# A change to a kernel

A Trainium2 kernel in raw Bass. Each change is traced through the code before it is run; then its result is given, and at the end why.

## The inputs

The reference program's inputs, by name, type and shape:

~~~text
x: float32 [3125, 256]
src: int32 [53125]
dst: int32 [53125]
edge_attr_10: float32 [53125, 10]
edge_attr_4: float32 [53125, 4]
L0_gnn_Wq: float32 [256, 256]
L0_gnn_bq: float32 [256]
L0_gnn_Wk: float32 [256, 256]
L0_gnn_bk: float32 [256]
L0_gnn_Wv: float32 [256, 256]
L0_gnn_bv: float32 [256]
L0_gnn_Ws: float32 [256, 256]
L0_gnn_bs: float32 [256]
L0_mix_Wqkv: float32 [1536, 256]
L0_mix_Wout: float32 [256, 512]
L0_mix_bout: float32 [256]
L0_ffn_gate_w: float32 [256, 8]
L0_ffn_gate_b: float32 [8]
L0_ffn_w1: float32 [8, 256, 1024]
L0_ffn_b1: float32 [8, 1024]
L0_ffn_w2: float32 [8, 1024, 256]
L0_ffn_b2: float32 [8, 256]
L1_gnn_w_00_0: float32 [64, 64]
L1_gnn_w_11_0: float32 [64, 64]
L1_gnn_w_01_1: float32 [64, 64]
L1_gnn_w_10_1: float32 [64, 64]
L1_gnn_fc_w1: float32 [10, 64]
L1_gnn_fc_w2: float32 [64, 1]
L1_mix_Wq: float32 [256, 256]
L1_mix_bq: float32 [256]
L1_mix_Wk: float32 [256, 256]
L1_mix_bk: float32 [256]
L1_mix_Wv: float32 [256, 256]
L1_mix_bv: float32 [256]
L1_mix_Wfc: float32 [256, 256]
L1_mix_bfc: float32 [256]
L1_ffn_W_gat: float32 [256, 16]
L1_ffn_att_src: float32 [4, 4]
L1_ffn_att_dst: float32 [4, 4]
L1_ffn_b_gat: float32 [16]
L1_ffn_ln_gamma: float32 [16]
L1_ffn_ln_beta: float32 [16]
L1_ffn_W1: float32 [4, 256, 512]
L1_ffn_b1: float32 [4, 512]
L1_ffn_W2: float32 [4, 512, 256]
L1_ffn_b2: float32 [4, 256]
L1_ffn_edge_index: int32 [2, 32768]
~~~

## The kernel

This version passes the check below. Parts that the changes do not touch are left out, as marked.

~~~python
import itertools
from contextlib import ExitStack
import concourse.bass as bass
from concourse import mybir
from concourse.bass import ds
F32 = mybir.dt.float32
I32 = mybir.dt.int32
BF = mybir.dt.bfloat16
ALU = mybir.AluOpType
ACT = mybir.ActivationFunctionType
AX = mybir.AxisListType
P = 128
N = 3125
D = 256
NB = (N + P - 1) // P
# ... lines 16 to 21 left out
NONODE = NPAD
E1 = 53125
C1 = (E1 + P - 1) // P
U = 8
# ... lines 26 to 28 left out
EG = 32768
CG = EG // P
C2 = (CG + NB + U - 1) // U * U
T2 = C2 + NB - 1
# ... lines 33 to 123 left out
class Steps:
    def __init__(self, nc, s, k, name, pairs, chunks, groups, e):
        self.nc, self.k, self.pairs, self.chunks, self.groups, self.e = nc, k, pairs, chunks, groups, e
# ... lines 127 to 152 left out
    def load(self, sp):
        sp.dma_start(self.last_i[:, :], self.pairs[P:self.chunks * P + 1:P, 0:1].rearrange("c b -> b c"),
# ... lines 155 to 172 left out
    def store_flags(self, sp):
        e = self.e
        if e.flags_tab is not None:
            sp.wait_ge(self.flagged, 2)
            for j, x in enumerate((self.starts, self.ends)):
# ... lines 178 to 184 left out
    def flip(self, pe):
        pe.wait_ge(self.cmp_done, 2)
        for j, x in enumerate((self.rel_t, self.from_node)):
# ... lines 188 to 190 left out
    def gather(self, pool):
        windows = self.pairs.rearrange("a b -> (a b)").rearrange("(c w) -> c w", w=2 * P)
# ... lines 193 to 255 left out
    def settle_rows(self, dve):
        v, c, e, groups = self.nc.vector, self.c, self.e, self.groups
        dve.wait_ge(self.flipped, 2)
        for j, x in enumerate((e.rel, e.src)):
# ... lines 260 to 273 left out
def segment_softmax(nc, k, name, groups, heads, score, valid, starts, ends, scale, x1, xnT):
    J = groups * heads // 4
    with Scope(nc) as s:
# ... lines 277 to 292 left out
        with nc.Block(no_gpsimd_drain=True) as block:
# ... lines 294 to 334 left out
            def _(dve):
# ... lines 336 to 358 left out
                for way, (out, flags, data) in enumerate(((f, starts, x), (b, ends, f))):
# ... lines 360 to 425 left out
class Loads:
    def __init__(self, nc, s, k, pj, a):
# ... lines 428 to 433 left out
        loads = [(pj.Wqkv[:, :, j * D:(j + 1) * D], a["L0_gnn_" + w].rearrange("(c p) f -> p c f", p=P))
                 for j, w in enumerate(("Wq", "Wk", "Wv"))]
        loads += [(k.Ws[:, :, :], a["L0_gnn_Ws"].rearrange("(c p) f -> p c f", p=P))]
        loads += [(pj.bias_qkv[:, j * D:(j + 1) * D], a["L0_gnn_" + w].rearrange("(a f) -> a f", a=1))
                  for j, w in enumerate(("bq", "bk", "bv"))]
# ... lines 439 to 446 left out
        loads += [(self.fc[t][:, :, :], a["L1_mix_" + w].rearrange("(j p) c -> p j c", p=P)) for t, w in enumerate(("Wk", "Wv", "Wfc"))]
        loads += [(k.bias1[:, j * D:(j + 1) * D], a["L1_mix_" + w].rearrange("(a f) -> a f", a=1))
                  for j, w in enumerate(("bk", "bv", "bfc"))]
# ... lines 450 to 452 left out
        with nc.Block(no_gpsimd_drain=True) as block:
# ... lines 454 to 461 left out
            def _(act):
                for to, of in loads:
                    act.dma_start(to, of, allow_slow_non_contiguous=True).then_inc(got_w, 16)
                for j, w in enumerate(("att_src", "att_dst")):
                    act.dma_start(k.gat_rows[:, j * 16:(j + 1) * 16],
                                 a["L1_ffn_" + w].rearrange("h e -> (h e)").rearrange("(a f) -> a f", a=1)).then_inc(got_w, 16)
                for j, w in enumerate(("b_gat", "ln_gamma", "ln_beta")):
# ... lines 469 to 473 left out
def turn_weights(nc, k, pj, ld, stats):
    with Scope(nc) as s:
# ... lines 476 to 481 left out
        with nc.Block(no_gpsimd_drain=True) as block:
            @block.tensor
            def _(pe):
                pe.wait_ge(ld.got_w, ld.count)
                for j, (x, _y) in enumerate(jobs):
# ... lines 487 to 490 left out
            def _(dve):
# ... lines 492 to 495 left out
                for j, (_x, y) in enumerate(jobs):
# ... lines 497 to 504 left out
def project0(nc, k, pj, q_parts, kv_tab, pairs, e):
    PER = 5
    LASTT = NB // B5 - 1
    with Scope(nc) as s:
# ... lines 509 to 531 left out
        steps = Steps(nc, s, k, "s1_", pairs, C1, G1, e)
        K8 = MH // 2
        with nc.Block(no_gpsimd_drain=True) as block:
# ... lines 535 to 644 left out
            def _(dve):
# ... lines 646 to 664 left out
                def turn(i, first=False, last=False):
                    c = Chain(dve, chain, i * (PER * B5))
                    for j in range(B5):
                        b = i * B5 + j
                        if not first:
# ... lines 670 to 705 left out
                turn(0, first=True)
# ... lines 707 to 757 left out
def attention(nc, k, e, q_parts, kv_tab, acc):
# ... lines 759 to 764 left out
    with Scope(nc) as s:
# ... lines 766 to 806 left out
        with nc.Block(no_gpsimd_drain=True) as block:
# ... lines 808 to 853 left out
            def _(act):
# ... lines 855 to 868 left out
                def first(j):
# ... lines 870 to 892 left out
                for j in range(batches):
# ... lines 894 to 897 left out
                    for x, hh in enumerate(halves_of(j)):
                        act.wait_ge(got[hh % RING], 16 * Q4 * (hh // RING + 1))
                        a(kv[:, slot(hh), 2 * D:W + D], below[:, x * Q4:(x + 1) * Q4, :], ACT.Exp, scale=SCALE).then_inc(exped, 1)
                    first(j + 1)
# ... lines 902 to 1220 left out
def experts0(nc, k, a, x0, buf, out_buf, pairs, pair, place_i):
# ... lines 1222 to 1224 left out
    with Scope(nc) as s:
# ... lines 1226 to 1236 left out
        scatter = Scatter(s, "x0_sc_", SORT_SCATTER, RETURN_SCATTER)
        NL = 4 + len(TC)
        with nc.Block(no_gpsimd_drain=True) as block:
            @block.sync
            def _(sp):
                for i in range(0, NE // 2):
                    for j in range(2):
                        e = i * 2 + j
                        sp.wait_ge(used, e + 1)
                        for c, (o, n) in enumerate(TC):
# ... lines 1247 to 1262 left out
            def _(pool):
                scatter.run(nc, k, pool, pairs, pair, place_i, pace=pace)
            @block.tensor
            def _(pe):
                pe.sem_inc(used, 2)
                def turn_rows(i, e, j):
                    pe.wait_ge(got[j], i * (16 * NL) + 16 * NL)
                    pe.wait_ge(kept, e + 1)
                    for c in range(KC):
                        for q, (o, n) in enumerate(TC):
                            ins = nc.tensor.transpose(ps_t[c][:, o:o + n], rows[0:n, j, q, c * P:(c + 1) * P], k.ident[0:n, 0:n])
                    ins.then_inc(turned, 1)
                def expert(i, j, last=False):
# ... lines 1276 to 1286 left out
                    for q, (o, n) in enumerate(TC):
# ... lines 1288 to 1301 left out
            def _(act):
                act.sem_inc(h_kept, 2)
                for i in range(0, NE // 2):
                    for j in range(2):
# ... lines 1306 to 1310 left out
                        for q, (o, n) in enumerate(TC):
# ... lines 1312 to 1315 left out
            def _(dve):
# ... lines 1317 to 1323 left out
                def turn(i, first=False, last=False):
                    for j in range(2):
# ... lines 1326 to 1328 left out
                        if not first:
                            dve.wait_ge(out[j], i * (16 * len(TC)))
                        for q, (o, n) in enumerate(TC):
# ... lines 1332 to 1334 left out
                turn(0, first=True)
# ... lines 1336 to 1338 left out
def return0(nc, k, out_buf, slot_i, factor, ef, angular, stats, pairs, pair, place_i, x0):
    with Scope(nc) as s:
# ... lines 1341 to 1348 left out
        scatter = Scatter(s, "re_sc_", RETURN_SCATTER, GRAM_SCATTER)
        with nc.Block(no_gpsimd_drain=True) as block:
# ... lines 1351 to 1365 left out
            def _(pool):
# ... lines 1367 to 1373 left out
                scatter.run(nc, k, pool, pairs, pair, place_i)
# ... lines 1375 to 1400 left out
RETURN_SCATTER = C2 // U - 8
GRAM_SCATTER = RETURN_SCATTER + 2
MIX_SCATTER = GRAM_SCATTER + 4
def sort_and_route(nc, k, edge_index, pairs, pair, place_i, buf, slot_i, factor, ef, x0):
    turns = C2 // U
    HP = 9
    assert turns % 2 == 0 and turns % HP == 0
    src_v = edge_index[0:1, :].rearrange("a (p c) -> (a p) c", p=P)
    dst_v = edge_index[1:2, :].rearrange("a (p c) -> (a p) c", p=P)
    with Scope(nc) as s:
        work = ef.h[:, :, :].rearrange("p a q -> p (a q)").bitcast(BF)
        assert 2 * ef.h.shape[1] * ef.h.shape[2] == 4 * U * P
        early = [x[:, :, :].rearrange("p a q -> p (a q)").bitcast(BF).rearrange("p (i u d) -> p i u d", u=U, d=P)
                 for x in (ef.rad_space, ef.emb_space)]
        LENT = early[0].shape[1]
        lo_t = work[:, 0:2 * U * P].rearrange("p (h u d) -> p h u d", h=2, u=U)
        same = work[:, 2 * U * P:4 * U * P].rearrange("p (h u d) -> p h u d", h=2, u=U)
        given = work[:, 0:4 * CG].bitcast(I32).rearrange("p (a c) -> p a c", a=2)
        digit_i = work[:, 0:4 * C2].bitcast(I32).rearrange("p (a c) -> p a c", a=2)
        loop = s.sb("so_loop", [P, 2, NB])
        digit = s.sb("so_digit", [P, 2, C2], BF)
        count_h = s.sb("so_count_h", [P, P], BF)
        later = x0.space
        assert later.shape[1] == C2 // U - 2 * LENT
        def lo(i):
            return early[i // LENT][:, i % LENT] if i < 2 * LENT else later[:, i - 2 * LENT]
        hi = s.sb("so_hi", [P, C2, NH], BF)
        upto = s.sb("so_upto", [P, C2, NH])
        not_before = s.sb("so_not_before", [P, P])
        flag = s.sb("so_flag", [P, NH, 2 * U])
        last = s.sb("so_last", [P, NH, 2 * U])
        slots = s.sb("so_slots", [P, NH, 2 * U])
        tot = s.sb("so_tot", [P, 3, NH])
        slot_base = flag.rearrange("p n s -> p (n s)").rearrange("p (s n) -> p s n", n=NH)
        start = s.sb("so_start", [P, 2, U, NH])
        part = s.sb("so_part", [P, 2, U, 2, NH], BF)
        pick = last.rearrange("p n s -> p (n s)").rearrange("p (u a n) -> p u a n", u=U, a=2)
        place = s.sb("so_place", [P, U])
        scatter = Scatter(s, "so_sc_", 0, SORT_SCATTER)
        spare = work[:, 2 * U * P:4 * U * P].bitcast(F32).rearrange("p (x d) -> p x d", d=D)
        xn, xT = spare[:, 0:2], spare[:, 2:4].rearrange("p x (c t) -> p x c t", t=P)
        scratch = work.bitcast(F32)
        rt = scratch[:, 0:6 * NB * NE].rearrange("p (x b e) -> p x b e", x=6, e=NE)
        rr = scratch[:, 6 * NB * NE:6 * NB * NE + 10 * NB].rearrange("p (x b) -> p x b", b=NB)
        S = [P, NB, NE]
        XR = 4
        sent_rows = s.sb("r0_rows", [P, XR, D])
        edge = sent_rows[0:1, 2:4, :].rearrange("p x d -> p (x d)").bitcast(I32).rearrange("p (a q b) -> p a q b", a=2, b=2)
        logits = s.sb("r0_logits", [P, NB, NE])
        bias = s.sb("r0_bias", [P, NE])
        send_i = s.sb("r0_send", [P, NB], I32)
        per_part = SLOTS * D // P
        run = next(x for x in range(512, 0, -1) if per_part % x == 0)
        ps_s = [s.ps(f"so_s{h}", [P, U, P]) for h in range(2)]
        ps_t = [s.ps(f"so_t{q}", [P, U // 2, P]) for q in range(2)]
        ps_g = [s.ps(f"so_g{h}", [P, 512]) for h in range(2)]
        ps_c = [ps_s[h].rearrange("p u d -> p (u d)")[:, 0:U * NH] for h in range(2)]
        ps_b = ps_t[0].rearrange("p u d -> p (u d)")[:, 0:2 * NH].rearrange("p (a n) -> p a n", a=2)
        got, iotas, chain, cleared, high, hot, counted, kept, tabled, summed, based = (
            s.sem("so_" + q) for q in ("got", "iotas", "chain", "cleared", "high", "hot", "counted", "kept", "tabled", "summed", "based"))
        turned, lowered, alike, ordered, begun, rounded, split, found, picked, ended, placed = (
            s.sem("so_" + q) for q in ("turned", "lowered", "alike", "ordered", "begun", "rounded", "split", "found", "picked", "ended",
                                       "placed"))
        sought, reduced = (s.sem("so_" + q) for q in ("sought", "reduced"))
        normed, turned_x, kept_x, done, taken, spread = (
            s.sem("r0_" + q) for q in ("normed", "turned", "kept", "done", "taken", "spread"))
        asked, exped, chosen, ranked, routed, zeroed, emptied, ready = (
            s.sem("r0_" + q) for q in ("asked", "exped", "chosen", "ranked", "routed", "zeroed", "emptied", "ready"))
        gone = [s.sem(f"r0_gone{x}") for x in range(XR)]
        ps_in, ps_all = (ps_t[q].rearrange("p u d -> p (u d)")[:, 0:NB * NE] for q in range(2))
        def looked(h):
            return ps_g[h][:, 0:2 * U * NH].rearrange("p (u a n) -> p u a n", u=U, a=2)
        with nc.Block(no_gpsimd_drain=True) as block:
            @block.sync
            def _(sp):
                sp.dma_start(given[:, 0, :], dst_v).then_inc(got, 16)
                sp.dma_start(given[:, 1, :], src_v).then_inc(got, 16)
                sp.wait_ge(zeroed, 1)
                sp.dma_start(buf[0:SLOTS, :].rearrange("s d -> (s d)").rearrange("(p m r) -> p m r", p=P, r=run),
                             wide(sent_rows[:, 0:2, :].rearrange("p x d -> p (x d)")[:, 0:run].unsqueeze(1),
                                  [P, per_part // run, run])).then_inc(emptied, 16)
# ... lines 1482 to 1488 stand in the diff
                ef.load(sp, 0, ef.AHEAD)
                per = KC * FE * 2 // (U * P)
                for load, first in ((x0.load1, 2 * LENT), (x0.load2, 2 * LENT + 2 * per)):
                    for e in range(2):
                        sp.wait_ge(turned, 2 * (first + (e + 1) * per))
                        load(sp, e)
            @block.gpsimd
            def _(pool):
                nc.gpsimd.memset(edge[:, 0], -1).then_inc(iotas, 1)
                nc.gpsimd.memset(edge[:, 1], NONODE).then_inc(iotas, 1)
                nc.gpsimd.memset(flag[:, :, 1:2 * U], 1.0).then_inc(cleared, 1)
                nc.gpsimd.memset(flag[:, :, 0:1], 0.0).then_inc(cleared, 1)
                pool.wait_ge(iotas, 2)
                pool.wait_ge(cleared, 2)
                pool.wait_ge(routed, 1)
                pool.wait_ge(emptied, 16)
                columns = scatter.turns * U
                def upto_turn(i):
                    return i if i <= NB else NB + (i - NB) * (columns - NB) // (turns - NB)
                for i in range(turns):
                    if i < NB:
                        n = P if i < NB - 1 else LAST
                        pool.wait_ge(ready, i + 1)
                        nc.gpsimd.indirect_dma_start(
                            out=buf, out_offset=bass.IndirectOffsetOnAxis(ap=send_i[0:n, i:i + 1], axis=0),
                            in_=sent_rows[0:n, i % XR, :], in_offset=None).then_inc(gone[i % XR], 16)
                    for c in range(upto_turn(i), upto_turn(i + 1)):
                        if c >= 2 * U and c % U == 0:
                            pool.wait_ge(scatter.sent[c // U % 2], 16 * U * (c // U // 2))
                        pool.wait_ge(placed, max(c // U + 1, i))
                        scatter.one(nc, pairs, pair, place_i, c // U, c)
                for h in range(2):
                    pool.wait_ge(scatter.sent[h], 16 * U * (scatter.turns // 2))
                for x in range(XR):
                    pool.wait_ge(gone[x], 16 * ((NB - 1 - x) // XR + 1))
            @block.tensor
            def _(pe):
                def turn_block(b):
                    pe.wait_ge(normed, b + 1)
                    if b >= 2:
                        pe.wait_ge(kept_x, b - 1)
                    for x in range(KC):
                        ins = nc.tensor.transpose(ps_t[b % 2][:, x, :], xn[:, b % 2, x * P:(x + 1) * P], k.ident[:, :])
                    ins.then_inc(turned_x, 1)
                def score_block(b):
                    pe.wait_ge(kept_x, b + 1)
                    if b >= 2:
                        pe.wait_ge(taken, b - 1)
                    for x in range(KC):
                        ins = nc.tensor.matmul(ps_g[b % 2][:, 0:NE], xT[:, b % 2, x, :], k.gate[:, x, :], start=(x == 0), stop=(x == KC - 1))
                    ins.then_inc(done, 1)
                nc.tensor.matmul(ps_g[0][:, 0:NE], k.ones[0:1, :], k.gate_b[:, :], start=True, stop=True).then_inc(spread, 1)
                pe.wait_ge(spread, 2)
                for i in range(turns):
                    pe.wait_ge(high, i // HP + 1)
                    pe.wait_ge(hot, i + 1)
                    if i >= 2:
                        pe.wait_ge(kept, i - 1)
                    for u in range(U):
                        c = i * U + u
                        ins = nc.tensor.matmul(ps_c[i % 2][:, u * NH:(u + 1) * NH], lo(i)[:, u, :], hi[:, c, :],
                                               start=(i < 2 and u == 0), stop=False,
                                               skip_group_check=True)
                    ins.then_inc(counted, 1)
                    if i < NB:
                        turn_block(i)
                    if 2 <= i < NB + 2:
                        score_block(i - 2)
                pe.wait_ge(chosen, 1)
                rhs = rt[:, 3].rearrange("p b e -> p (b e)")
                nc.tensor.matmul(ps_in, k.upper[:, :], rhs, start=True, stop=True)
                nc.tensor.matmul(ps_all, k.ones[:, :], rhs, start=True, stop=True).then_inc(ranked, 1)
                def turn_low(i, q):
                    if i >= 1:
                        pe.wait_ge(lowered, 2 * i - 1 + q)
                    for x in range(U // 2):
                        ins = nc.tensor.matmul(ps_t[q][:, x, :], lo(i)[:, q * (U // 2) + x, :], k.ident_h[:, :], start=True, stop=True)
                    ins.then_inc(turned, 1)
                def compare(i, q):
                    h = i % 2
                    pe.wait_ge(lowered, 2 * i + 1 + q)
                    if i >= 2:
                        pe.wait_ge(ordered, i - 1)
                    for x in range(U // 2):
                        u = q * (U // 2) + x
                        ins = nc.tensor.matmul(ps_s[h][:, u, :], lo_t[:, h, u, :], lo_t[:, h, u, :], start=True, stop=True)
                    ins.then_inc(alike, 1)
                def look(i, q):
                    h = i % 2
                    pe.wait_ge(split, i + 1)
                    if i >= 2:
                        pe.wait_ge(picked, i - 1)
                    for x in range(U // 2):
                        u = q * (U // 2) + x
                        ins = nc.tensor.matmul(looked(h)[:, u, :, :].rearrange("p a n -> p (a n)"), lo_t[:, h, u, :],
                                               part[:, h, u, :, :].rearrange("p a n -> p (a n)"), start=(u == 0), stop=False, skip_group_check=True)
                    ins.then_inc(sought, 1)
                def rank(i):
                    h = i % 2
                    pe.wait_ge(ordered, i + 1)
                    for u in range(U):
                        ins = nc.tensor.matmul(looked(h)[:, u, 1, :], same[:, h, u, :], hi[:, i * U + u, :], start=False, stop=True,
                                               skip_group_check=True)
                    ins.then_inc(found, 1)
                pe.wait_ge(tabled, 1)
                nc.tensor.matmul(ps_b[:, 0, :], k.upper[:, :], tot[:, 0], start=True, stop=True)
                nc.tensor.matmul(ps_b[:, 1, :], k.ones[:, :], tot[:, 0], start=True, stop=True).then_inc(summed, 1)
                pe.wait_ge(based, 1)
                turn_low(0, 0)
                turn_low(0, 1)
                pe.wait_ge(kept, turns)
                for i in range(turns):
                    for q in range(2):
                        compare(i, q)
                        look(i, q)
                        if i + 1 < turns:
                            turn_low(i + 1, q)
                    if i >= 1:
                        rank(i - 1)
                rank(turns - 1)
            @block.scalar
            def _(act):
                for i in range(turns):
                    if i < NB:
                        if i >= 2:
                            act.wait_ge(turned_x, i - 1)
                        normed_block(nc, k, act, i, xn[:, i % 2, :], normed)
                    if 1 <= i <= NB:
                        act.wait_ge(turned_x, i)
                        if i >= 3:
                            act.wait_ge(done, i - 2)
                        nc.scalar.activation(xT[:, (i - 1) % 2], ps_t[(i - 1) % 2][:, 0:KC, :], ACT.Copy).then_inc(kept_x, 1)
                    act.wait_ge(counted, i + 1)
                    nc.scalar.activation(upto[:, i * U:(i + 1) * U, :].rearrange("p u n -> p (u n)"), ps_c[i % 2], ACT.Copy).then_inc(kept, 1)
                act.wait_ge(asked, 1)
                nc.scalar.activation(rt[:, 1], rt[:, 0], ACT.Exp).then_inc(exped, 1)
                def row(b):
                    if b >= NB:
                        return
                    if b >= XR:
                        act.wait_ge(gone[b % XR], 16 * (b // XR))
                    normed_block(nc, k, act, b, sent_rows[:, b % XR, :], ready)
                act.wait_ge(emptied, 16)
                act.wait_ge(ended, 32)
                row(0)
                row(1)
                def lower(i):
                    h = i % 2
                    for q in range(2):
                        act.wait_ge(turned, 2 * i + q + 1)
                        if i >= 2:
                            act.wait_ge(sought, 2 * i - 3 + q)
                        nc.scalar.activation(lo_t[:, h, q * (U // 2):(q + 1) * (U // 2), :], ps_t[q][:, :, :], ACT.Copy).then_inc(lowered, 1)
                def round_start(i):
                    h = i % 2
                    act.wait_ge(begun, i + 1)
                    if i >= 2:
                        act.wait_ge(sought, 2 * i - 2)
                    nc.scalar.activation(part[:, h, :, 0, :], start[:, h], ACT.Copy).then_inc(rounded, 1)
                round_start(0)
                for i in range(turns):
                    lower(i)
                    if i + 1 < turns:
                        round_start(i + 1)
                    row(i + 2)
            @block.vector
            def _(dve):
                v = nc.vector
                c = Chain(dve, chain)
                v.memset(sent_rows[:, 0:2, :], 0.0).then_inc(zeroed, 1)
                ef.clear(dve)
                dve.wait_ge(got, 32)
                v.tensor_copy(pair[:, 0:CG, 0], given[:, 0, :])
                v.tensor_copy(pair[:, 0:CG, 1], given[:, 1, :])
                v.memset(pair[:, CG:C2, 0], NONODE)
                c.link(v.memset(pair[:, CG:C2, 1], 0))
                v.tensor_copy(loop[:, 0, :], k.node_id[:, :])
                c.link(v.tensor_scalar(loop[:, 1, :], k.node_id[:, :], float(NONODE), None, ALU.subtract))
                c.link(v.tensor_tensor(loop[:, 1, :], loop[:, 1, :], k.node_mask[:, :], ALU.mult))
                c.link(v.tensor_scalar(loop[:, 1, :], loop[:, 1, :], float(NONODE), None, ALU.add))
                c.link(v.tensor_tensor(loop[:, 0, :], loop[:, 0, :], k.node_mask[:, :], ALU.mult))
                v.tensor_copy(pair[:, CG:CG + NB, 0], loop[:, 1, :])
                c.link(v.tensor_copy(pair[:, CG:CG + NB, 1], loop[:, 0, :]))
                c.link(v.tensor_scalar(digit_i[:, 0, :], pair[:, :, 0], P - 1, None, ALU.bitwise_and))
                c.link(v.tensor_scalar(digit_i[:, 1, :], pair[:, :, 0], 7, None, ALU.arith_shift_right))
                c.link(v.tensor_copy(digit[:, :, :], digit_i[:, :, :]))
                c.link(v.tensor_copy(count_h[:, :], k.count_row[:, 0:P]))
                dve.wait_ge(spread, 1)
                v.tensor_copy(bias[:, :], ps_g[0][:, 0:NE]).then_inc(spread, 1)
                dve.wait_ge(spread, 2)
                for i in range(turns):
                    if i % HP == 0:
                        v.tensor_tensor(hi[:, i * U:(i + HP) * U, :], wide(count_h[:, 0:NH].unsqueeze(1), [P, HP * U, NH]),
                                        wide(digit[:, 1, i * U:(i + HP) * U].unsqueeze(2), [P, HP * U, NH]), ALU.is_equal).then_inc(high, 1)
                    v.tensor_tensor(lo(i), wide(count_h[:, :].unsqueeze(1), [P, U, P]),
                                    wide(digit[:, 0, i * U:(i + 1) * U].unsqueeze(2), [P, U, P]), ALU.is_equal).then_inc(hot, 1)
                    if 3 <= i < NB + 3:
                        dve.wait_ge(done, i - 2)
                        v.tensor_tensor(logits[:, i - 3, :], ps_g[(i - 3) % 2][:, 0:NE], bias[:, :], ALU.add).then_inc(taken, 1)
                c.link(v.tensor_tensor(not_before[:, :], wide(k.count_col[:, 0:1], [P, P]), k.count_row[:, 0:P], ALU.is_ge))
                c.link(v.tensor_scalar(not_before[:, :], not_before[:, :], -1.0, None, ALU.mult))
                dve.wait_ge(taken, NB)
                c.link(v.tensor_reduce(rr[:, 0], logits[:, :, :], AX.X, ALU.max))
                v.tensor_tensor(rt[:, 0], logits[:, :, :], wide(rr[:, 0].unsqueeze(2), S), ALU.subtract).then_inc(asked, 1)
                dve.wait_ge(exped, 1)
                v.tensor_reduce(rr[:, 1], rt[:, 1], AX.X, ALU.add)
                c.link(v.tensor_reduce(rr[:, 2], rt[:, 1], AX.X, ALU.max))
                v.reciprocal(rr[:, 3], rr[:, 1])
                c.link(v.tensor_tensor(rt[:, 2], rt[:, 1], wide(rr[:, 2].unsqueeze(2), S), ALU.is_lt))
                c.link(v.scalar_tensor_tensor(out=rt[:, 2], in0=rt[:, 2], scalar=100.0, in1=wide(k.count_row[:, 0:NE].unsqueeze(1), S),
                                              op0=ALU.mult, op1=ALU.add))
                c.link(v.tensor_reduce(rr[:, 4], rt[:, 2], AX.X, ALU.min))
                v.tensor_tensor(rt[:, 3], rt[:, 2], wide(rr[:, 4].unsqueeze(2), S), ALU.is_equal).then_inc(chosen, 1)
                dve.wait_ge(ranked, 1)
                whole = ps_all.rearrange("p (b e) -> p b e", e=NE)
                for x in range(NE):
                    ins = v.tensor_tensor_scan(rt[:, 4, :, x], wide(k.ones[:, 0:1], [P, NB]), whole[:, :, x], 0.0, ALU.mult, ALU.add)
                c.link(ins)
                c.link(v.tensor_tensor(rt[:, 5], rt[:, 4], whole, ALU.subtract))
                c.link(v.tensor_tensor(rt[:, 5], rt[:, 5], ps_in.rearrange("p (b e) -> p b e", e=NE), ALU.add))
                c.link(v.tensor_tensor(rt[:, 5], rt[:, 5], rt[:, 3], ALU.mult))
                c.link(v.tensor_reduce(rr[:, 5], rt[:, 5], AX.X, ALU.add))
                v.tensor_scalar(rr[:, 6], rr[:, 5], float(CAP), None, ALU.is_lt)
                c.link(v.tensor_scalar(rr[:, 7], rr[:, 5], float(CAP - 1), None, ALU.min))
                v.tensor_tensor(rr[:, 3], rr[:, 3], rr[:, 2], ALU.mult)
                c.link(v.scalar_tensor_tensor(out=rr[:, 8], in0=rr[:, 4], scalar=float(CAP), in1=rr[:, 7], op0=ALU.mult, op1=ALU.add))
                v.tensor_tensor(factor[:, :], rr[:, 3], rr[:, 6], ALU.mult)
                v.tensor_copy(slot_i[:, :], rr[:, 8])
                c.link(v.tensor_scalar(rr[:, 7], k.node_id[:, :], float(SLOTS), None, ALU.add))
                c.link(v.tensor_tensor(rr[:, 9], rr[:, 8], rr[:, 7], ALU.subtract))
                c.link(v.tensor_tensor(rr[:, 9], rr[:, 9], rr[:, 6], ALU.mult))
                c.link(v.tensor_tensor(rr[:, 9], rr[:, 9], rr[:, 7], ALU.add))
                v.tensor_copy(send_i[:, :], rr[:, 9]).then_inc(routed, 1)
                dve.wait_ge(routed, 1)
                dve.wait_ge(cleared, 2)
                dve.wait_ge(kept, turns)
                c.link(v.tensor_copy(last[:, :, :], upto[:, (turns - 2) * U:turns * U, :].rearrange("p s n -> p n s")))
                c.link(v.tensor_tensor_scan(slots[:, :, :].rearrange("p n s -> p (n s)"), flag[:, :, :].rearrange("p n s -> p (n s)"),
                                            last[:, :, :].rearrange("p n s -> p (n s)"), 0.0, ALU.mult, ALU.add))
                v.tensor_copy(tot[:, 0], slots[:, :, 2 * U - 1]).then_inc(tabled, 1)
                dve.wait_ge(tabled, 1)
                c.link(v.tensor_tensor(slots[:, :, :], slots[:, :, :], last[:, :, :], ALU.subtract))
                dve.wait_ge(summed, 1)
                c.link(v.tensor_tensor_scan(tot[:, 1], wide(k.ones[:, 0:1], [P, NH]), ps_b[:, 1, :], 1.0, ALU.mult, ALU.add))
                c.link(v.tensor_tensor(tot[:, 1], tot[:, 1], ps_b[:, 1, :], ALU.subtract))
                c.link(v.tensor_tensor(tot[:, 2], tot[:, 1], ps_b[:, 0, :], ALU.add))
                v.tensor_tensor(slot_base[:, :, :], slots[:, :, :].rearrange("p n s -> p s n"),
                                wide(tot[:, 2].unsqueeze(1), [P, 2 * U, NH]), ALU.add).then_inc(based, 1)
                dve.wait_ge(based, 1)
                def begin(i):
                    h = i % 2
                    if i >= 2:
                        dve.wait_ge(split, i - 1)
                    v.tensor_tensor(start[:, h], upto[:, i * U:(i + 1) * U, :], slot_base[:, h * U:(h + 1) * U, :], ALU.add).then_inc(begun, 1)
                def divide(i):
                    h = i % 2
                    dve.wait_ge(rounded, i + 1)
                    v.tensor_tensor(part[:, h, :, 1, :], start[:, h], part[:, h, :, 0, :], ALU.subtract).then_inc(split, 1)
                def order(i):
                    h = i % 2
                    if i >= 2:
                        dve.wait_ge(found, i - 1)
                    dve.wait_ge(alike, 2 * i + 2)
                    v.tensor_tensor(same[:, h], ps_s[h][:, :, :], wide(not_before[:, :].unsqueeze(1), [P, U, P]), ALU.mult).then_inc(ordered, 1)
                def finish(i):
                    dve.wait_ge(found, i + 1)
                    v.tensor_tensor(pick[:, :, :, :], looked(i % 2),
                                    wide(hi[:, i * U:(i + 1) * U, :].unsqueeze(2), [P, U, 2, NH]), ALU.mult).then_inc(picked, 1)
                    dve.wait_ge(picked, i + 1)
                    if i >= 1:
                        dve.wait_ge(placed, i)
                    v.tensor_reduce(place[:, :], pick[:, :, :, :].rearrange("p u a n -> p u (a n)"), AX.X, ALU.add).then_inc(reduced, 1)
                    dve.wait_ge(reduced, i + 1)
                    v.tensor_copy(place_i[:, i * U:(i + 1) * U], place[:, :]).then_inc(placed, 1)
                begin(0)
                begin(1)
                divide(0)
                for i in range(turns):
                    order(i)
                    if i + 1 < turns:
                        divide(i + 1)
                    if i >= 1:
                        finish(i - 1)
                    if i + 2 < turns:
                        begin(i + 2)
# ... lines 1774 to 1783 stand in the diff
            in_=pair[:, c, :], in_offset=None).then_inc(self.sent[i % 2], 16)
    def run(self, nc, k, pool, pairs, pair, place_i, pace=None):
# ... lines 1786 to 1799 stand in the diff
    LOADS = C1 * P // LD
    AHEAD = 4
    def __init__(self, nc, s, a, attr, emb, e, scale):
        Q, W2, T = self.Q, self.W2, self.TILES
        assert C1 * P % self.LD == 0 and T * 32 == P and 10 * W2 <= 32
        self.nc, self.a, self.e, self.scale, self.emb_loads = nc, a, e, scale, emb
        self.emb_space = s.sb("ef_emb", [P, 2, 2 * Q])
        self.emb = self.emb_space[:, :, :].rearrange("p a (b q) -> p (a b) q", q=Q)
        self.w1 = s.sb("ef_w1", [P, 64 * W2])
        self.w2 = s.sb("ef_w2", [64 * W2, 32])
        self.h = s.sb("ef_h", [64 * W2, T, Q])
        self.rad_space = s.sb("ef_rad", [P, 2, 2 * Q])
        self.rad = self.rad_space[:, :, 0:Q]
        self.rad_tab = nc.dram_tensor("edge_radial", [C1, P], F32, kind="Internal").ap()
        self.rad_loads = self.rad_tab.rearrange("c e -> (c e)").rearrange("(l t a q) -> l t a q", t=T, a=W2, q=Q)
        self.attr_tab = attr.rearrange("(c e) m -> c (e m)", e=P)
        self.zeroed, self.got_w, self.hid, self.acted, self.radial, self.taken, self.turned_in = (
            s.sem("ef_" + q) for q in ("zeroed", "got_w", "hid", "acted", "radial", "taken", "turned_in"))
        self.got = [s.sem(f"ef_got{j}") for j in range(self.AHEAD)]
        self.stored = [s.sem(f"ef_stored{j}") for j in range(2)]
    def banks(self, s, name):
        return [s.ps(f"{name}_h{j}", [P, self.Q]) for j in range(self.HB)], [s.ps(f"{name}_r{j}", [P, self.Q]) for j in range(2)]
    def clear(self, dve):
        self.nc.vector.memset(self.w1[:, :], 0.0).then_inc(self.zeroed, 1)
        self.nc.vector.memset(self.w2[:, :], 0.0).then_inc(self.zeroed, 1)
    def weights(self, sp):
        sp.wait_ge(self.zeroed, 2)
        for n in range(self.W2):
            for t in range(self.TILES):
                sp.dma_start(self.w1[t * 32 + n * 10:t * 32 + (n + 1) * 10, n * 64:(n + 1) * 64], self.a["L1_gnn_fc_w1"]).then_inc(self.got_w, 16)
            sp.dma_start(self.w2[n * 64:(n + 1) * 64, n:n + 1], self.a["L1_gnn_fc_w2"]).then_inc(self.got_w, 16)
    def load(self, sp, first, last):
        for x in range(first, last):
            j = x % self.AHEAD
            if x >= self.AHEAD:
                sp.wait_ge(self.hid, self.TILES * (x - self.AHEAD + 1))
            sp.dma_start(self.emb[:, j, :], self.emb_loads[x]).then_inc(self.got[j], 16)
    def store(self, sp, x):
        sp.wait_ge(self.taken, x + 1)
        for t in range(self.TILES):
            sp.dma_start(self.rad_loads[x, t], self.rad[t * 32:t * 32 + self.W2, x % 2, :]).then_inc(self.stored[x % 2], 16)
    def multiply(self, pe, ps_h, ps_r, hs):
        T = self.TILES
        def reduced(x):
            if x >= 2:
                pe.wait_ge(self.taken, x - 1)
            pe.wait_ge(self.acted, T * (x + 1))
            for t in range(T):
                ins = self.nc.tensor.matmul(ps_r[x % 2][t * 32:(t + 1) * 32, :], self.w2[:, :], hs[x % 2][:, t, :], start=True, stop=True)
            ins.then_inc(self.radial, 1)
        pe.wait_ge(self.got_w, 16 * self.W2 * (T + 1))
        for x in range(self.LOADS):
            j = x % self.AHEAD
            pe.wait_ge(self.got[j], 16 * (x // self.AHEAD + 1))
            for t in range(T):
                n = T * x + t
                if n >= self.HB:
                    pe.wait_ge(self.acted, n - self.HB + 1)
                lo, hi = t * 32, t * 32 + 10 * self.W2
                self.nc.tensor.matmul(ps_h[n % self.HB][:, :], self.w1[lo:hi, :], self.emb[lo:hi, j, :], start=True, stop=True).then_inc(self.hid, 1)
            if x:
                reduced(x - 1)
        reduced(self.LOADS - 1)
    def activate(self, act, ps_h, ps_r, hs):
        T = self.TILES
        SILU_NORM = 1.679177
        def take(x):
            if x >= 2:
                act.wait_ge(self.stored[x % 2], 16 * T * (x // 2))
            act.wait_ge(self.radial, x + 1)
            self.nc.scalar.activation(self.rad[:, x % 2, :], ps_r[x % 2][:, :], ACT.Copy,
                                      scale=float(SILU_NORM / 8.0 * self.scale)).then_inc(self.taken, 1)
        for x in range(self.LOADS):
            if x >= 2:
                act.wait_ge(self.radial, x - 1)
            for t in range(T):
                n = T * x + t
                act.wait_ge(self.hid, n + 1)
                self.nc.scalar.activation(hs[x % 2][:, t, :], ps_h[n % self.HB][:, :], ACT.Silu, scale=float(10.0 ** -0.5)).then_inc(self.acted, 1)
            if x:
# ... lines 1880 to 1887 left out
def gram1(nc, k, x_tab, sums, e, ef, angular, factor, acc, pairs, pair, place_i):
    with Scope(nc) as s:
# ... lines 1890 to 1901 left out
        scatter = Scatter(s, "g1_sc_", GRAM_SCATTER, MIX_SCATTER)
        with nc.Block(no_gpsimd_drain=True) as block:
# ... lines 1904 to 1911 left out
            def _(pool):
# ... lines 1913 to 1916 left out
                scatter.run(nc, k, pool, pairs, pair, place_i)
# ... lines 1918 to 1986 left out
def mixer_matrix1(nc, k, sums, G, g_bias, pairs, pair, place_i):
    HD = 32
    with Scope(nc) as s:
# ... lines 1990 to 1997 left out
        scatter = Scatter(s, "m1x_sc_", MIX_SCATTER, C2 // U)
        wkT, wvT, wfcT = k.fcT
        bk, bv, bfc = (k.bias1[:, j * D:(j + 1) * D] for j in range(3))
        with nc.Block(no_gpsimd_drain=True) as block:
            @block.gpsimd
            def _(pool):
                scatter.run(nc, k, pool, pairs, pair, place_i)
# ... lines 2005 to 2057 left out
def convolve(nc, k, e, x_tab, factor, acc):
    turns = T1 // U
    M = 64
    RT = 4
    with Scope(nc) as s:
# ... lines 2063 to 2074 left out
        with nc.Block(no_gpsimd_drain=True) as block:
# ... lines 2076 to 2111 left out
            def _(dve):
# ... lines 2113 to 2133 left out
                def add(i, blocks):
                    for u, b in enumerate(blocks):
# ... lines 2136 to 2150 left out
def combine1(nc, k, a, acc, G, g_bias, e2, pairs2, stats):
    M = 64
    with Scope(nc) as s:
# ... lines 2154 to 2164 left out
        st = Steps(nc, s, k, "s2_", pairs2, C2, G2, e2)
        names = ("L1_gnn_w_00_0", "L1_gnn_w_10_1", "L1_gnn_w_01_1", "L1_gnn_w_11_0")
        with nc.Block(no_gpsimd_drain=True) as block:
            @block.sync
            def _(sp):
                for j, n in enumerate(names):
# ... lines 2171 to 2276 left out
def gate_rows(nc, k, h_tab, d_parts, xnT, row_cols, x1):
    with Scope(nc) as s:
# ... lines 2279 to 2290 left out
        with nc.Block(no_gpsimd_drain=True) as block:
# ... lines 2292 to 2330 left out
            def _(dve):
# ... lines 2332 to 2340 left out
                def turn(i, first=False, last=False):
                    c = Chain(dve, chain, i * (PER * B5) + 1)
                    for j in range(B5):
# ... lines 2344 to 2346 left out
                        if not first:
# ... lines 2348 to 2357 left out
                turn(0, first=True)
# ... lines 2359 to 2432 left out
def gate_scores(nc, k, e, h_tab, d_parts, rows, score, x1, xnT, y_tab):
    turns = T2 // U
    RT = 4
    with Scope(nc) as s:
# ... lines 2437 to 2453 left out
        with nc.Block(no_gpsimd_drain=True) as block:
# ... lines 2455 to 2489 left out
            def _(pe):
# ... lines 2491 to 2500 left out
                def fetch(i):
# ... lines 2502 to 2506 left out
                    for u, b in enumerate(blocks_of(nc, mybir.EngineType.PE, e, i)):
# ... lines 2508 to 2560 left out
def gate_sums(nc, k, e, rows, weight, acc, x1, xnT):
    W = 16 + H2
    W3 = 64
    turns = T2 // U
# ... lines 2565 to 2572 left out
    with Scope(nc) as s:
# ... lines 2574 to 2582 left out
        with nc.Block(no_gpsimd_drain=True) as block:
            @block.tensor
            def _(pe):
# ... lines 2586 to 2595 left out
                for i in range(turns):
# ... lines 2597 to 2599 left out
                    for u, b in enumerate(blocks):
# ... lines 2601 to 2730 left out
def experts1(nc, k, x1, y, back, y_tab, gates, out):
# ... lines 2732 to 2735 left out
    with Scope(nc) as s:
# ... lines 2737 to 2741 left out
        with nc.Block(no_gpsimd_drain=True) as block:
            @block.sync
            def _(sp):
                for x, b in enumerate(order):
# ... lines 2746 to 2753 left out
            def _(act):
                for q, x in enumerate(by_pe):
# ... lines 2756 to 2761 left out
            def _(pe):
                for q, x in enumerate(by_pe):
# ... lines 2764 to 2773 left out
            def _(dve):
                v = nc.vector
                for x, b in enumerate(order):
# ... lines 2777 to 2845 left out
def program(nc, a, out):
    with Scope(nc) as s:
# ... lines 2848 to 2855 left out
        pairs2 = dram("pairs2", [(C2 + 1) * P, 2], I32)
        make_constants(nc, k)
        with Scope(nc) as g:
            e1 = Graph(g, "e1_", G1, streamed=True)
            with Scope(nc) as t:
                q_parts = t.sb("q_parts", [P, NB, 3, D], BF)
                with Scope(nc) as t2:
# ... lines 2863 to 2868 left out
                    project0(nc, k, pj, q_parts, kv_tab, a["pairs"], e1)
# ... lines 2870 to 2877 left out
            with Scope(nc) as side:
                angular = side.sb("ef_angular", [P, G1, P, 4])
                pair = side.sb("gating_pair", [P, C2, 2], I32)
                place_i = side.sb("gating_place", [P, C2], I32)
                with Scope(nc) as t:
# ... lines 2883 to 2886 left out
                    sort_and_route(nc, k, a["L1_ffn_edge_index"], pairs2, pair, place_i, slots, slot_i, factor, ef, x0)
                    experts0(nc, k, a, x0, slots, slots_out, pairs2, pair, place_i)
                    stats = LayerStats(nc, t, k, "n2_")
                    return0(nc, k, slots_out, slot_i, factor, ef, angular, stats, pairs2, pair, place_i, x0)
                    stats.finish()
                recycle_semaphores(nc)
                with Scope(nc) as t:
# ... lines 2894 to 2896 left out
                    with Scope(nc) as t2:
                        factors = t2.sb("factors", [P, G1 * P, 4])
                        with Scope(nc) as t3:
                            sums = t3.sb("sums", [P, 3, D + 1])
                            gram1(nc, k, x_tab, sums, e1, ef, angular, factors, acc, pairs2, pair, place_i)
                            mixer_matrix1(nc, k, sums, G, g_bias, pairs2, pair, place_i)
# ... lines 2903 to 2932 left out
def kernel(**inputs):
# ... lines 2934 to 2938 left out
    pairs = np.full(((C1 + 1) * P, 2), NONODE, dst.dtype)
    pairs[:, 1] = 0
    pairs[0, 0] = -1
    pairs[1:E1 + 1, 0] = dst
    pairs[1:E1 + 1, 1] = src
    arrays["pairs"] = pairs
# ... lines 2945 to 2960 left out
~~~

## The check

Each version is built for the chip and then run in the instruction-level simulator with its race detector on. The run must end, and the outputs must be finite and agree with the reference within bounds. A version can fail by a data race, a semaphore race, a deadlock, NaN or inf, wrong values, a read of memory that it has not written, or a refusal by the build. The simulator fills memory that was never written with NaN and refuses most reads of bytes that still belong to an earlier tile.

## Change 1, to the kernel above

~~~diff
--- before.py
+++ after.py
@@ -1482,7 +1482,10 @@
                 sp.wait_ge(iotas, 2)
                 sp.dma_start(pairs[0:1, :], edge[0:1, 0, 0, :]).then_inc(ended, 16)
                 sp.dma_start(pairs[C2 * P + 1:(C2 + 1) * P, :].rearrange("(a r) b -> a r b", a=1), edge[:, 1, 0:P - 1, :]).then_inc(ended, 16)
-                sp.wait_ge(ended, 32)
+                sp.wait_ge(high, 1)
+                sp.dma_start(pairs[Scatter.FILLED * P + 1:C2 * P + 1, :].rearrange("(c p) b -> p c b", p=P),
+                             pair[:, Scatter.FILLED:C2, :]).then_inc(ended, 16)
+                sp.wait_ge(ended, 48)
                 sp.wait_ge(emptied, 16)
                 ef.weights(sp)
                 sp.wait_ge(turned, 4 * LENT)
@@ -1774,10 +1777,13 @@
                 finish(turns - 1)
                 dve.wait_ge(placed, turns)
 class Scatter:
+    FILLED = CG + NB
     def __init__(self, s, name, first, last):
         self.first, self.turns = first, last - first
         assert self.turns % 2 == 0
         self.sent = [s.sem(name + f"sent{h}") for h in range(2)]
+    def columns(self, i):
+        return range((self.first + i) * U, min((self.first + i + 1) * U, self.FILLED))
     def one(self, nc, pairs, pair, place_i, i, c):
         nc.gpsimd.indirect_dma_start(
             out=pairs, out_offset=bass.IndirectOffsetOnAxis(ap=place_i[:, c:c + 1], axis=0),
@@ -1786,14 +1792,13 @@
         for i in range(self.turns):
             if i >= 2:
                 pool.wait_ge(self.sent[i % 2], 16 * U * (i // 2))
-            for u in range(U):
-                c = (self.first + i) * U + u
+            for u, c in enumerate(self.columns(i)):
                 if pace is not None:
                     for sem, count in pace(i * U + u):
                         pool.wait_ge(sem, count)
                 self.one(nc, pairs, pair, place_i, i, c)
         for h in range(2):
-            pool.wait_ge(self.sent[h], 16 * U * (self.turns // 2))
+            pool.wait_ge(self.sent[h], 16 * sum(len(self.columns(i)) for i in range(h, self.turns, 2)))
 class EdgeRadial:
     Q, W2, TILES, HB = 512, 2, 4, 6
     LD = Q * W2 * TILES
~~~

### Trace

1. Hunks in order.
   - Sync stream of `sort_and_route`: `sp.wait_ge(ended, 32)` goes. A wait on `high`, a third DMA from `pair[:, FILLED:C2, :]` into the tail of `pairs` with `ended` +16, and `sp.wait_ge(ended, 48)` come in.
   - `Scatter` gains `FILLED = CG + NB` and `columns(i)`, a range capped at `FILLED`.
   - `Scatter.run`: the inner loop goes over `columns(i)`, and the closing waits on `sent[h]` sum the real column counts.

2. Constants. NB = 25, CG = 256, C2 = (256 + 25 + 7)//8*8 = 288, FILLED = 281, turns = 36. RETURN_SCATTER is 28, GRAM_SCATTER 30, MIX_SCATTER 34. Seven columns, 281 to 287, are no longer scattered. The DMA covers rows 281*128 + 1 = 35969 to 36864, which is 896 rows of 7*128, so the shapes agree at [128, 7, 2]. The table has (C2 + 1)*P = 36992 rows, so the access is in bounds. `FILLED` uses module names set before the class statement runs.

3. Do columns 281 to 287 really sort into the last 896 places? Their key is NONODE = NPAD, above every node. Ties rank by slot, since `ps_c[i % 2]` accumulates one count per parity and u, and the scan runs over the 2U slots. Slot is c mod 16: column 280 gives 8, and columns 281 to 287 give 9 to 15. The only other NONODE keys are the 3200 - 3125 = 75 masked loops of column 280, in slot 8, so they rank before the padding. The scan over `tot` starts at 1.0, so places run 1 to 36864, and the padding takes exactly 35969 to 36864. All of these rows hold (NONODE, 0), so their order among themselves is immaterial. Values hold.

4. Are the bytes of `pair[:, 281:288, :]` written before the new DMA reads them? `v.memset(pair[:, CG:C2, 0], NONODE)` and `c.link(v.memset(pair[:, CG:C2, 1], 0))` come before the loop copies, which touch only columns 256 to 280. The first increment of `high` comes from the `hi` compare, several linked operations later on the same queue. The Trainium skill's PSUM page states that VectorE's queue is strict FIFO; the helper `Chain` is not printed, but each link is used as a completion wait. No later printed line of this block writes `pair`. The read is covered.

5. Can the new `sp.wait_ge(high, 1)` deadlock? DVE reaches the first `high` after `got` >= 32, given by sync's first two DMAs, and `spread` >= 1, given by the first matmul. It also uses no `ended`. Sync has issued both loads, and `zeroed` and `iotas` come without sync. No cycle. `high` has one incrementing engine, so value 1 can only be the first compare.

6. `Scatter.run` counts. For `m1x_sc_`, first = 34 and turns = 2: columns(0) is 272 to 279, eight; columns(1) is 280 alone. Closing waits are 128 on `sent[0]` and 16 on `sent[1]`, matching the increments. For the Gram pass, turns 30 to 33 end at column 271, so each range is full, and the middle wait at i = 2 asks 16*8*1 = 128, as sent. The return pass, 28 and 29, is full too. A short range occurs only in the very last turn, so the `i >= 2` wait never meets it. The `sort_and_route` pool loop uses `scatter.one` over `scatter.turns * U` columns and is unaffected.

7. Who else waits on `ended`? The scalar stream has, before `row(0)`:
   - `act.wait_ge(emptied, 16)`
   - `act.wait_ge(ended, 32)`

   No hunk touches it. Earlier, `ended` received exactly two DMAs, 16 each, so 32 meant both had landed. Now three DMAs feed it, for a total of 48.

   Can the third be in flight, or landed, while one of the first two is not? Sync issues DMA 1 and DMA 2, then waits only for `high`, then issues DMA 3; the removed `sp.wait_ge(ended, 32)` stood before any further increment. `high` is DVE work and depends on neither of the first two transfers. So 32 can be made of DMA 1 + DMA 2, DMA 1 + DMA 3, DMA 2 + DMA 3, or parts of all three. The Trainium skill's DMA page states that completion is not FIFO per issuing engine, and that when DMAs in flight share a semaphore a partial-count wait can pass before an earlier one has landed.

8. Does anything earlier on the scalar queue close this? Act reaches the line after `asked` and `exped`, which hang on the router's `taken` and `done`, and those on `normed` and `turned_x`; none waits on `ended`. `emptied` is another semaphore, for a DMA issued earlier. Long elapsed time makes the bad case unlikely in practice, but no ordering exists between DMA 3's increment and the act wait.

9. What the wait protected. `edge` is a view of `sent_rows[0:1, 2:4, :]`, read by DMA 1 and DMA 2; `row(2)` and `row(3)` overwrite slots 2 and 3. The wait also orders the fixed writes to `pairs` ahead of the scatters, through `lowered`, `alike`, `ordered`, `found`, `placed`. Pool itself never waits on `ended`. So DMA 3's writes to the tail of `pairs` are unordered with the indirect writes into `pairs`, though the real places are disjoint by step 3. These data hazards follow from the same ambiguous wait and lie after it.

10. The remaining operand question: the DMA has dim 0 as partitions with a contiguous inner pair of int32, and HWDGE with no cast; 896 short runs are far under 65,535 descriptors. Nothing is seen there for the build to refuse.

11. Weighing. Values, bounds, counts and progress all close. What stays open is `act.wait_ge(ended, 32)` against three unordered +16 sources: a wait that different increments can meet, on every schedule since nothing orders DMA 3 after it. The data races of step 9 are downstream of it. The forecast is a semaphore race on `ended`.

Verdict before the run: it fails with a semaphore race (chance of passing: 5 in 100).

### Result

The version failed with a semaphore race.

~~~text
SemaphoreRace: Activation (I-28619) waits for semaphore $138 so_ended >= 32, which can be met by SP (I-25936) (incremented it to 16), SP (I-25937) (incremented it to 32) and also by SP (I-25937) (incremented it to 32), SP (I-25939) (incremented it to 48): on hardware the wait may pass after either.
~~~

## Trying a fix

Step 7 found this: I-25936 and I-25937 are the two `edge` DMAs, I-25939 the padding DMA, and I-28619 is `act.wait_ge(ended, 32)`. The wait must count all 48; that also puts the padding write before the scatters, which restoring sync's wait for 32 alone would not.

~~~diff
--- before.py
+++ after.py
@@ -1633,5 +1633,5 @@
                     normed_block(nc, k, act, b, sent_rows[:, b % XR, :], ready)
                 act.wait_ge(emptied, 16)
-                act.wait_ge(ended, 32)
+                act.wait_ge(ended, 48)
                 row(0)
                 row(1)
~~~

Three DMAs give `ended` 48 in all, so neither wait for 48 can be met without every one of them. Progress holds: the third DMA needs only the first `high`, which needs nothing after the scalar wait. Through `lowered` to `placed`, the scatters then follow the padding write. The remaining risk is a fault hidden later, such as the short last turn of `m1x_sc_`, whose counts of 128 and 16 close. Chance of passing: 92 in 100.

The patched version passed the check.

The run confirms that 48 clears the message and that no later fault shows in the check; it was not run on a chip. The patch cures the fault and keeps the whole change; `row(0)` now also waits for the padding write. "The wait must count all 48" is too strong for the message alone: a semaphore of its own for that DMA would also make 32 unambiguous, but the padding write would then still be unordered with the scatters unless something waited for that semaphore. The forecast's "needs only the first `high`" is too narrow: sync first passes `sp.wait_ge(zeroed, 1)` and `sp.wait_ge(iotas, 2)`.

## Why change 1 failed

The rule: a wait for at least a count of DMA increments is safe against an increment it did not count only if that increment is ordered after the wait, or after the increments that it counted. The Trainium skill's DMA page gives the reason: DMAs of one issuing engine need not complete in issue order. Before the change `ended` received two increments of 16 in all, so 32 meant both.

A chip is exposed for the same reason. That the long scalar work before the wait makes actual corruption unlikely there is inferred; it was not run.

The trace in hindsight. The forecast was right, by the real cause. Step 7 decided it.

Step 4 rested on the unprinted `Chain`, and step 3 on unprinted NPAD and node mask. The patched version keeps the `FILLED` DMA, the capped columns and the `high` wait, and passes, so these doubts are closed for the check. Step 9 lays both of its hazards on the ambiguity of the wait. That holds for `edge`; the unordered writes to `pairs` come from a wait that does not count the padding DMA, and would stay with an unambiguous 32. With 48 the scatters come after all three DMAs through `lowered`, and the patched version does not have them.

To carry over. When a change adds a DMA to a semaphore that already counts others, or removes the wait that separated them, recheck every wait on that semaphore in all engine streams: each increment that a wait does not count must be ordered after the wait, or after the increments that it counts.
